# A change to a kernel

A Trainium2 kernel in raw Bass. Each change is traced through the code before it is run; then its result is given, and at the end why.

## The inputs

From the reference program:

~~~python
kernel_name = 'mk_metaformer_d2_conv_nchw1024_r4_f7f9a3'
~~~

The reference program's inputs, by name, type and shape:

~~~text
x: float32 [32, 256, 14, 14]
L0_conv_c1_centroids: float32 [64, 16, 4]
L0_conv_c1_lut: float32 [64, 16, 64]
L0_conv_c1_invt: float32 []
L0_conv_c2_centroids: float32 [64, 16, 9]
L0_conv_c2_lut: float32 [64, 16, 64]
L0_conv_c2_invt: float32 []
L0_conv_c3_centroids: float32 [16, 16, 4]
L0_conv_c3_lut: float32 [16, 16, 256]
L0_conv_c3_invt: float32 []
L0_conv_bn1_g: float32 [64]
L0_conv_bn1_b: float32 [64]
L0_conv_bn2_g: float32 [64]
L0_conv_bn2_b: float32 [64]
L0_conv_bn3_g: float32 [256]
L0_conv_bn3_b: float32 [256]
L0_ffn_router_w: float32 [32, 256]
L0_ffn_expert_weights: float32 [32, 256, 256]
L1_conv_W1: float32 [8, 16, 256]
L1_conv_b1: float32 [8, 16]
L1_conv_W2: float32 [8, 256, 16]
L1_conv_b2: float32 [8, 256]
L1_conv_Wg: float32 [8, 256]
L1_conv_bg: float32 [8]
L1_ffn_Wm: float32 [256, 256]
L1_ffn_bm: float32 [256]
L1_ffn_expert_emb: float32 [32, 16]
L1_ffn_W1: float32 [16, 32, 128]
L1_ffn_b1: float32 [16, 128]
L1_ffn_W2: float32 [16, 128, 32]
L1_ffn_b2: float32 [16, 32]
L1_ffn_Wo: float32 [256, 256]
L1_ffn_bo: float32 [256]
~~~

## The kernel

This version passes the check below. Parts that the changes do not touch are left out, as marked.

~~~python
from contextlib import ExitStack
import concourse.bass as bass
from concourse import mybir
F32 = mybir.dt.float32
F32R = mybir.dt.float32r
U32 = mybir.dt.uint32
ALU = mybir.AluOpType
ACT = mybir.ActivationFunctionType
AX = mybir.AxisListType
B, C, HH = 32, 256, 14
HW = HH * HH
IMGS = 2
CH = IMGS * HW
T = B // IMGS
SUB = 98
NSUB = CH // SUB
# ... lines 17 to 20 left out
E0 = 32
NH, NE, HD, HID = 8, 16, 32, 128
NEG = -3.0e38
EPS_LN_C, EPS_LN_T = 1e-6, 1e-5
def wait(eng, sem, value):
    if not (isinstance(value, int) and value <= 0):
        eng.wait_ge(sem, value)
def staged(eng, front, back, count=T, slots=1, late=None):
    def step(s, i=0):
        for k in range(slots):
            for lag, part in enumerate((front, back, late)):
                t = s - lag
                if part is not None and (t >= 0 if isinstance(i, int) else True) and t < count:
                    part(k, i * 2 + t, i + t // 2, t % 2)
# ... lines 35 to 46 left out
def build(nc, x, c1T, c2T, c3T, invts, lut1, lut2, lut3, bn1, bn2, bn3, routerT, w_moe,
          se_w1T, se_b1, se_w2T, se_b2, se_wgT, se_bg, wm, bm, emb, w1, b1, w2, b2, wo, bo, out):
    with ExitStack() as ctx:
        def sb(name, shape, dt=F32):
            return ctx.enter_context(nc.sbuf_tensor(name, shape, dt))
        def sem(name):
            return nc.alloc_semaphore(name=name)
# ... lines 54 to 61 left out
        V = sb("V", [128, 2, T, CH])
# ... lines 63 to 66 left out
        xs, vv = xv[:, 0], xv[:, 1]
        sq = sb("sq", [128, 2, CH])
        rs = sb("rs", [128, CH])
# ... lines 70 to 82 left out
        mean_w = sb("mean_w", [128, 128])
        ident = sb("ident", [128, 128])
# ... lines 85 to 108 left out
        eps_t = sb("eps_t", [128, 1])
        ps_ctx = ctx.enter_context(ExitStack())
        psMO = ps_ctx.enter_context(nc.psum_tensor("psMO", [128, 2, 512], F32))
        psN = ps_ctx.enter_context(nc.psum_tensor("psN", [128, 2, 512], F32))
        ps4 = ps_ctx.enter_context(nc.psum_tensor("ps4", [128, 4, 512], F32))
        psM, psO = psMO[:, 0], psMO[:, 1]
# ... lines 115 to 245 left out
        class Centroids:
# ... lines 247 to 259 left out
            def scale(self, eng):
# ... lines 261 to 295 left out
        class Norm:
# ... lines 297 to 300 left out
                    sem(f"{name}_{x}") for x in ("mean", "dev", "sqr", "var", "log", "rstd", "done"))
# ... lines 302 to 309 left out
            def act_square(self, eng, t, d):
                wait(eng, self.dev, t + 1)
                eng.activation(sq[:], d, ACT.Square).then_inc(self.sqr, 1)
            def pe_var(self, eng, t):
                wait(eng, self.sqr, t + 1)
                for h in range(2):
                    m = eng.matmul(self.bank[:, 0:CH], mean_w[:], sq[:, h], start=(h == 0), stop=(h == 1))
                m.then_inc(self.var, 1)
            def act_rstd(self, eng, t):
                wait(eng, self.var, t + 1)
                wait(eng, self.done, t)
                eng.activation(rs[:], self.bank[:, 0:CH], ACT.Ln, bias=self.eps[:, 0:1]).then_inc(self.log, 1)
                wait(eng, self.log, t + 1)
                eng.activation(rs[:], rs[:], ACT.Exp, scale=-0.5).then_inc(self.rstd, 1)
            def dve_norm(self, eng, t, d, dst):
                wait_alone(eng, self.rstd, t + 1)
                return eng.tensor_tensor(dst, d, rs[:].unsqueeze(1).to_broadcast([128, 2, CH]), ALU.mult)
        def bn_coefs(name, halves, P, gb):
            s = sem(f"{name}_bn")
            with nc.Block() as block:
                @block.vector
                def _(eng):
# ... lines 332 to 341 left out
                    eng.tensor_tensor(bnb[0:P, 0:halves], g[:, :, 1], bnt[0:P, 0:halves], ALU.subtract).then_inc(s, 1)
                @block.scalar
                def _(eng):
                    eng.wait_ge(s, 1)
                    eng.activation(bnt[0:P, 0:halves], aggr[0:P, 0:halves, 1], ACT.Ln,
                                   bias=eps_t[0:P, 0:1]).then_inc(s, 1)
                    eng.wait_ge(s, 2)
                    eng.activation(bnt[0:P, 0:halves], bnt[0:P, 0:halves], ACT.Exp, scale=-0.5).then_inc(s, 1)
# ... lines 350 to 353 left out
        def amm8(name, first, KP, which, lut_s, blocks, mask, Y, SR):
            per = 64 // blocks
            with phase() as c2:
                def sb2(n, shape, dt=F32):
                    return c2.enter_context(nc.sbuf_tensor(f"{name}_{n}", shape, dt))
# ... lines 359 to 378 left out
                S = {x: sem(f"{name}_{x}") for x in (
                    "wr", "one", "full", "frow", "xsum", "mean", "dev", "sqr", "sqs", "var", "ln", "rstd", "nrm", "vr", "nsc", "max",
                    "tr", "nmt", "sc", "exp", "z", "lz", "rec", "bc", "mul", "look", "lut", "out", "st")}
                ld = [sem(f"{name}_ld{u}") for u in range(3)]
                def live(c):
                    return 0 <= c < T
                with nc.Block() as block:
                    @block.sync
                    def _(eng):
                        if not first:
                            pad_store(eng, (0,))
                        for t in range(T):
                            if first:
                                if t == 2:
                                    constants_sync(eng)
                                wait(eng, S["dev"], t - 1)
# ... lines 395 to 415 left out
                    def _(eng):
# ... lines 417 to 427 left out
                        for s in range(T):
                            if first:
                                u = s % 2
                                wait(eng, ld[u], (s // 2 + 1) * 32)
                                wait(eng, S["mean"], s)
# ... lines 433 to 435 left out
                                wait(eng, S["sqr"], s + 1)
                                wait(eng, S["var"], s)
                                eng.tensor_tensor(qh[:], sq[:, 0], sq[:, 1], ALU.add).then_inc(S["sqs"], 1)
                                wait(eng, S["rstd"], s + 1)
                                eng.tensor_tensor(V[:, :, s], V[:, :, s], rs[:].unsqueeze(1).to_broadcast([128, 2, CH]),
                                                  ALU.mult).then_inc(S["nrm"], 1)
                                wait(eng, S["nrm"], s + 1)
                                wait(eng, S["nsc"], (s - 1) * NSUB * 2)
                                eng.tensor_copy(vr[:, u], V[:, :, s]).then_inc(S["vr"], 1)
# ... lines 445 to 450 left out
                    def _(eng):
# ... lines 452 to 533 left out
                        for s in range(T + 4):
# ... lines 535 to 539 left out
                            if first and live(n):
                                wait(eng, S["xsum"], n + 1)
                                wait(eng, S["lz"], n - 2)
                                eng.matmul(psM[:, 0:CH], mean_w[:], xh[:], start=True, stop=True).then_inc(S["mean"], 1)
# ... lines 544 to 556 left out
                            if first and live(n):
                                wait(eng, S["sqs"], n + 1)
                                eng.matmul(psM[:, 0:CH], mean_w[:], qh[:], start=True, stop=True).then_inc(S["var"], 1)
# ... lines 560 to 578 left out
                            if live(f):
# ... lines 580 to 582 left out
                                mm.then_inc(S["tr"], 1)
                    @block.vector
                    def _(eng):
                        def negmax(f, sub):
                            if sub == 0:
                                wait(eng, S["tr"], f)
                            for bank in range(2):
# ... lines 590 to 597 left out
                                eng.tensor_reduce(dst, src, AX.X, ALU.max, negate=True).then_inc(S["max"], 1)
                        def weigh(l, r):
# ... lines 600 to 602 left out
                            eng.tensor_tensor(at8[:, js], exs[:, l % 2, js], ps4[:, :, 0:CH], ALU.mult).then_inc(S["mul"], 1)
# ... lines 604 to 622 left out
                        for s in range(T + 5):
# ... lines 624 to 626 left out
                            if first and live(n):
                                wait(eng, S["mean"], n + 1)
                                eng.tensor_tensor(V[:, :, n], xs[:, n % 2], psM[:, 0:CH].unsqueeze(1).to_broadcast([128, 2, CH]),
                                                  ALU.subtract).then_inc(S["dev"], 1)
# ... lines 631 to 645 left out
                    def _(eng):
                        def expo(m, r):
# ... lines 648 to 650 left out
                            eng.activation(exs[:, m % 2, 4 * r:4 * r + 4], ps4[:, :, 0:CH], ACT.Exp).then_inc(S["exp"], 1)
# ... lines 652 to 655 left out
                        for s in range(T + 4):
# ... lines 657 to 659 left out
                            if first and live(n):
                                wait(eng, S["dev"], n + 1)
                                wait(eng, S["sqs"], n)
                                eng.activation(sq[:], V[:, :, n], ACT.Square).then_inc(S["sqr"], 1)
                            if live(l - 1):
# ... lines 665 to 668 left out
                                eng.activation(Y[:, l - 1], psO[:, 0:HALF], ACT.Copy).then_inc(S["out"], 1)
                            if first and live(n):
                                wait(eng, S["var"], n + 1)
                                wait(eng, S["nrm"], n)
                                eng.activation(rs[:], psM[:, 0:CH], ACT.Ln, bias=eps_c[:, 0:1]).then_inc(S["ln"], 1)
                                wait(eng, S["ln"], n + 1)
                                eng.activation(rs[:], rs[:], ACT.Exp, scale=-0.5).then_inc(S["rstd"], 1)
                            if live(m):
                                expo(m, 1)
                            if live(m):
                                wait(eng, S["z"], m + 1)
                                eng.activation(rzb[:], psM[:, 0:CH], ACT.Ln).then_inc(S["lz"], 1)
                            if live(f):
                                wait(eng, S["tr"], f + 1)
# ... lines 683 to 687 left out
                                eng.activation(dst, src, ACT.Copy).then_inc(S["nmt"], 1)
                            if live(m):
                                wait(eng, S["lz"], m + 1)
                                eng.activation(rzb[:], rzb[:], ACT.Exp, scale=-1.0).then_inc(S["rec"], 1)
        def bn_pairs(name, gb):
            s = sem(f"{name}_bn")
            with nc.Block() as block:
                @block.tensor
                def _(eng):
                    eng.wait_ge(s, 1)
                    eng.matmul(psM[:, 0:2], pair_w[:], aggr[:, 0], start=True, stop=True).then_inc(s, 1)
                @block.vector
                def _(eng):
# ... lines 701 to 703 left out
                    eng.tensor_copy(aggr[:, 1], psM[:, 0:2]).then_inc(s, 1)
# ... lines 705 to 712 left out
                    eng.tensor_tensor(bnb[:, 0:1], gb[:, 1:2], bnt[:, 0:1], ALU.subtract).then_inc(s, 1)
                @block.scalar
                def _(eng):
                    eng.wait_ge(s, 4)
                    eng.activation(bnt[:, 1:2], bnt[:, 1:2], ACT.Ln, bias=eps_t[:, 0:1]).then_inc(s, 1)
                    eng.wait_ge(s, 5)
                    eng.activation(bnt[:, 1:2], bnt[:, 1:2], ACT.Exp, scale=-0.5).then_inc(s, 1)
# ... lines 720 to 724 left out
        s_pad0, s_pad, s_padst = sem("s_pad0"), sem("s_pad"), [sem(f"s_padst{q}") for q in range(PQ)]
# ... lines 726 to 737 left out
        def pad_fill(eng):
            for q in range(PQ):
                eng.wait_ge(s_pad0, q + 1)
                for t in range(q * TQ, (q + 1) * TQ):
                    m = eng.activation(ypad[:, t, 1:1 + HH, 1:1 + HH], YA[:, t].rearrange("p (r w) -> p r w", r=HH), ACT.Relu,
                                       bias=bnb[:, 0:1], scale=bns[:, 0:1])
# ... lines 744 to 748 left out
        with phase() as c2:
            def sb2(n, shape, dt=F32):
                return c2.enter_context(nc.sbuf_tensor(f"c_{n}", shape, dt))
# ... lines 752 to 762 left out
            S = {x: sem(f"c_{x}") for x in (
# ... lines 764 to 766 left out
            with nc.Block() as block:
# ... lines 768 to 783 left out
                def _(eng):
                    for s in range(T + 4):
# ... lines 786 to 839 left out
                        if live(f):
# ... lines 841 to 843 left out
                            mm.then_inc(S["tr"], 1)
# ... lines 845 to 853 left out
                def _(eng):
                    def negmax(f, b):
                        wait(eng, S["nsc"], f * 2 + b + 1)
                        if b == 0:
                            wait(eng, S["tr"], f)
# ... lines 859 to 872 left out
                    for s in range(T + 5):
# ... lines 874 to 879 left out
                        if live(l):
                            wait(eng, S["bc"], l + 1)
                            wait(eng, S["lut"], l)
                            eng.tensor_tensor(at4[:], exs[:, l % 2], ps4[:, :, 0:HALF], ALU.mult).then_inc(S["mul"], 1)
# ... lines 884 to 886 left out
                def _(eng):
                    for s in range(T + 4):
                        n, f, m, l = s, s - 1, s - 2, s - 3
                        if live(m):
                            wait(eng, S["sc"], m + 1)
                            wait(eng, S["mul"], m - 1)
                            eng.activation(exs[:, m % 2], ps4[:, :, 0:HALF], ACT.Exp).then_inc(S["exp"], 1)
                        if live(n):
                            wait(eng, S["sc"], n - 2)
                            wait(eng, S["yr"], n - 2)
                            eng.activation(y[:, n % 3], YB[:, n], ACT.Relu, bias=bnb[:, 0:1], scale=bns[:, 0:1]).then_inc(S["y"], 1)
                        if live(l - 1):
                            wait(eng, S["lut"], l)
                            eng.activation(OUT[:, :, l - 1], psMO[:, :, 0:CH], ACT.Copy).then_inc(S["out"], 1)
                        if live(f):
                            wait(eng, S["tr"], f + 1)
                            eng.activation(nmT[:], psN[:, 0, 0:CH], ACT.Copy).then_inc(S["nmt"], 1)
                        if live(m):
                            wait(eng, S["z"], m + 1)
                            eng.activation(rzb[:], psN[:, 1, 0:HALF], ACT.Ln).then_inc(S["lz"], 1)
                            wait(eng, S["lz"], m + 1)
                            eng.activation(rzb[:], rzb[:], ACT.Exp, scale=-1.0).then_inc(S["rec"], 1)
# ... lines 909 to 911 left out
        Q = {k: sem(f"q_{k}") for k in ("w", "wo", "set", "hi", "mm1", "gel", "put", "got", "acc", "rt")}
        q_wst = sem("q_wst")
        q_ex = [sem(f"q_ex{a}") for a in range(2)]
        q_stk = [sem(f"q_stk{a}") for a in range(2)]
        q_wb = [sem(f"q_wb{a}") for a in range(3)]
        q_st = [sem(f"q_st{a}") for a in range(2)]
# ... lines 918 to 927 left out
        def sbd(name, shape, dt=F32):
            return d_ctx.enter_context(nc.sbuf_tensor(name, shape, dt))
# ... lines 930 to 933 left out
        GC = 2
        NGR = T // GC
        GS = GC * NSUB
        XB = 5
        r_ctx = ExitStack()
        def sbr(name, shape, dt=F32):
            return r_ctx.enter_context(nc.sbuf_tensor(name, shape, dt))
        router_s = sbr("router_s", [128, 2, E0])
        before = sbr("before", [SUB, SUB])
        before_r = sbr("before_r", [SUB, SUB], F32R)
        iota_i = sbr("iota_i", [SUB, E0 + TILES + 1], U32)
        rev = sbr("rev", [SUB, E0])
        tiles_f = sbr("tiles_f", [E0, TILES])
        expert_f = sbr("expert_f", [E0, 1])
        xnb = sbr("xnb", [SUB, XB, NSUB, C])
        dl = sbr("dl", [SUB, GS, E0])
        exa = sbr("exa", [SUB, GS, E0])
        am = sbr("am", [SUB, GS, E0])
        sc2 = sbr("sc2", [SUB, GS, E0])
        MK = sbr("MK", [SUB, 2, GS, E0])
        MS = sbr("MS", [SUB, GS, E0], F32R)
        MM = sbr("MM", [SUB, 2, GS, E0])
        mx = sbr("mx", [SUB, 6, GS])
        sl = sbr("sl", [SUB, 2, GS])
        rows_s = sbr("rows_s", [SUB, 2, E0])
        st = sbr("st", [E0, 2, 3])
        col = sbr("col", [E0, 8])
        vec = sbr("vec", [E0, 3])
# ... lines 962 to 971 stand in the diff
        d_sc = [sem(f"d_sc{b}") for b in range(XB)]
        def freed_by(e):
            last = 0
            for h in range(2):
                lo, hi = max(512 * e, T * CH * h), min(512 * e + 512, T * CH * (h + 1))
                if lo < hi:
                    last = max(last, (hi - 1 - T * CH * h) // CH + 1)
            return last
        def of_chunk(t):
            return V[:, :, t]
        with nc.Block() as block:
            @block.sync
            def _(eng):
                eng.dma_start(router_s[:], routerT.rearrange("(h p) e -> p h e", p=128)).then_inc(D["w"], 16)
                todo = sorted(range(E0), key=lambda e: (freed_by(e), e))
                def weights(chunks):
                    while todo and freed_by(todo[0]) <= chunks:
                        e = todo.pop(0)
                        wait(eng, D["pre"], freed_by(e))
                        eng.dma_start(w_moe_s[:, 512 * e:512 * e + 512].rearrange("p (h c) -> p h c", h=2),
                                      w_moe[e].rearrange("(h p) c -> p h c", p=128)).then_inc(D["wm"], 16)
                for t in range(T):
                    wait(eng, D["x1"], t - 1)
                    for h in range(2):
                        eng.dma_start(xs[:, t % 2, h].rearrange("p (b w) -> p b w", b=IMGS), x_v[t, :, h]).then_inc(d_ld[t % 2], 16)
# ... lines 997 to 1000 left out
            def _(eng):
                eng.memset(before[:], 1.0).then_inc(D["set"], 1)
# ... lines 1003 to 1006 left out
                eng.memset(owned[:], 0.0).then_inc(D["set"], 1)
                eng.wait_ge(D["set"], 2)
                eng.affine_select(out=before[:], in_=before[:], compare_op=ALU.is_ge, fill=0.0, base=-1,
                                  pattern=[[1, SUB]], channel_multiplier=-1).then_inc(D["set"], 1)
# ... lines 1011 to 1013 left out
                eng.wait_ge(D["set"], 3)
                eng.tensor_copy(before_r[:], before[:]).then_inc(D["const"], 1)
                eng.wait_ge(s_zf, ZQ * 16)
                for t in range(T):
                    wait(eng, D["slot"], t // GC + 1)
                    wait(eng, D["ev"], 2 * (t + 1))
                    for s in range(NSUB):
                        for j in range(2):
                            eng.indirect_dma_start(
                                xg_d.ap(), bass.IndirectOffsetOnAxis(ap=SLOT[:, t * NSUB + s, j:j + 1], axis=0),
                                xnb[:, t % XB, s], None).then_inc(d_sc[t % XB], 16)
                for b in range(XB):
                    eng.wait_ge(d_sc[b], (T - b + XB - 1) // XB * 16 * NSUB * 2)
            @block.vector
            def _(eng):
                count = [0]
                def step(ins):
                    ins.then_inc(D["chain"], 1)
                    count[0] += 1
                    eng.wait_ge(D["chain"], count[0])
                def many(i):
                    return mx[:, i].unsqueeze(2).to_broadcast([SUB, GS, E0])
                def residual_in(t):
                    for h in range(2):
                        m = eng.scalar_tensor_tensor(out=pre[t % 2][:, h], in0=OUT[:, h, t], scalar=bns[:, h:h + 1],
                                                     in1=V[:, h, t], op0=ALU.mult, op1=ALU.add)
                    m.then_inc(D["pre"], 1)
                def residual(t):
# ... lines 1042 to 1063 stand in the diff
                    step(eng.scalar_tensor_tensor(out=am[:], in0=dl[:], scalar=0.0, in1=revb, op0=ALU.is_equal, op1=ALU.mult))
                    step(eng.tensor_reduce(mx[:, 1], am[:], AX.X, ALU.max))
                    step(eng.tensor_tensor(MK[:, 0], am[:], many(1), ALU.is_equal))
                    step(eng.scalar_tensor_tensor(out=sc2[:], in0=MK[:, 0], scalar=NEG, in1=dl[:], op0=ALU.mult, op1=ALU.add))
                def second_best(g):
                    wait(eng, D["e2"], g)
                    eng.tensor_reduce(mx[:, 2], sc2[:], AX.X, ALU.max).then_inc(D["top"], 1)
                    eng.wait_ge(D["top"], g + 1)
                    step(eng.tensor_tensor(am[:], sc2[:], many(2), ALU.is_equal))
                    step(eng.tensor_tensor(am[:], am[:], revb, ALU.mult))
                    step(eng.tensor_reduce(mx[:, 3], am[:], AX.X, ALU.max))
                    step(eng.tensor_tensor(MK[:, 1], am[:], many(3), ALU.is_equal))
                    wait(eng, D["rank"], g)
                    eng.tensor_tensor(MS[:], MK[:, 0], MK[:, 1], ALU.add).then_inc(D["mask"], 1)
                def grow(g):
                    old, new = st[:, g % 2], st[:, (g + 1) % 2]
                    eng.tensor_tensor(vec[:, 0:1], old[:, 0:1], old[:, 2:3], ALU.add)
                    eng.scalar_tensor_tensor(out=vec[:, 1:2], in0=old[:, 1:2], scalar=float(ROWS), in1=old[:, 2:3],
                                             op0=ALU.mult, op1=ALU.add)
                    wait(eng, D["tot"], g + 1)
                    step(eng.tensor_tensor(new[:, 0:1], old[:, 0:1], tot_ps, ALU.add))
                    step(eng.tensor_scalar(col[:, 0:1], new[:, 0:1], 1.0 / ROWS, (ROWS - 1) / (2.0 * ROWS), ALU.mult, ALU.add))
                    step(eng.tensor_scalar(col[:, 1:2], col[:, 0:1], 8388608.0, None, ALU.add))
                    step(eng.tensor_scalar(new[:, 1:2], col[:, 1:2], -8388608.0, None, ALU.add))
                    step(eng.tensor_tensor(col[:, 2:3], new[:, 1:2], old[:, 1:2], ALU.subtract))
                    eng.tensor_scalar(rhs_n[:], before[0:E0, 0:E0], col[:, 2:3], old[:, 1:2], ALU.mult, ALU.add).then_inc(D["rhsn"], 1)
                def place(g):
# ... lines 1091 to 1095 left out
                    eng.tensor_tensor(rhs_v[:], ident[0:E0, 0:E0].unsqueeze(1).to_broadcast([E0, 3, E0]),
                                      vec[:].unsqueeze(2).to_broadcast([E0, 3, E0]), ALU.mult).then_inc(D["rhsv"], 1)
                    step(eng.tensor_tensor(col[:, 4:5], col[:, 3:4], col[:, 2:3], ALU.add))
                    step(eng.scalar_tensor_tensor(out=col[:, 6:7], in0=col[:, 2:3], scalar=1.0, in1=vec[:, 2:3],
                                                  op0=ALU.min, op1=ALU.mult))
                    step(eng.tensor_tensor(new[:, 2:3], old[:, 2:3], col[:, 6:7], ALU.add))
                def slots(g):
                    pos = psP[0:SUB, 0:GS * E0].rearrange("p (s e) -> p s e", e=E0)
                    def row(i):
                        return rows_s[:, i].unsqueeze(1).to_broadcast([SUB, GS, E0])
                    wait(eng, D["rowv"], g + 1)
                    wait(eng, D["rank"], g + 1)
                    step(eng.tensor_tensor(am[:], pos, row(0), ALU.is_ge))
                    step(eng.tensor_tensor(am[:], am[:], row(1), ALU.mult))
                    step(eng.tensor_tensor(am[:], am[:], pos, ALU.add))
                    step(eng.tensor_tensor(MM[:], MK[:], am[:].unsqueeze(1).to_broadcast([SUB, 2, GS, E0]), ALU.mult))
                    step(eng.tensor_reduce(sl[:], MM[:], AX.X, ALU.add))
                    part = slice(g * GS, (g + 1) * GS)
                    eng.tensor_copy(SLOT[:, part].rearrange("p s j -> p j s"), sl[:]).then_inc(D["slot"], 1)
                def shares(g):
                    part = slice(g * GS, (g + 1) * GS)
                    wait(eng, D["exp"], g + 1)
                    wait(eng, D["e2"], g + 1)
                    step(eng.tensor_reduce(mx[:, 4], exa[:], AX.X, ALU.add))
                    step(eng.reciprocal(P12[:, part, 0], mx[:, 4]))
                    eng.tensor_tensor(P12[:, part, 1], mx[:, 5], P12[:, part, 0], ALU.mult)
                    step(eng.scalar_tensor_tensor(out=owned[:], in0=tiles_f[:], scalar=col[:, 3:4], in1=owned[:],
                                                  op0=ALU.is_lt, op1=ALU.add))
# ... lines 1124 to 1144 stand in the diff
                        shares(g - 1)
                    if not placing and g >= 0:
                        best(g)
                        second_best(g)
                shares(NGR - 1)
                eng.tensor_scalar(owned[:], owned[:], -1.0, float(NGR), ALU.mult, ALU.add).then_inc(D["own"], 1)
                eng.wait_ge(D["eid"], 1)
                eng.tensor_copy(EID[:], psP[0:1, 0:TILES])
            @block.scalar
            def _(eng):
                def relu(t):
                    wait(eng, D["pre"], t + 1)
# ... lines 1157 to 1195 stand in the diff
                        wait(eng, D["top"], g + 1)
# ... lines 1197 to 1230 stand in the diff
                def totals(g):
                    wait(eng, D["mask"], g + 1)
                    wait(eng, D["slot"], g)
                    for k in range(GS):
                        m = eng.matmul(tot_ps, MS[:, k].bitcast(F32), ones_c[0:SUB], start=(k == 0), stop=(k == GS - 1))
                    m.then_inc(D["tot"], 1)
                def next_tile(g):
                    wait(eng, D["rhsn"], g + 1)
                    eng.matmul(nb_ps, rhs_n[:], ones_c[0:E0], start=True, stop=True).then_inc(D["nb"], 1)
                def ranks(g):
                    wait(eng, D["rhsv"], g + 1)
                    eng.matmul(psP[0:SUB, 0:GS * E0], before_r[:], MS[:].rearrange("p s e -> p (s e)"), start=True, stop=False)
                    for k in range(GS - 1):
                        eng.matmul(psP[0:SUB, (k + 1) * E0:GS * E0], ones_r[0:SUB, 0:SUB],
                                   MS[:, k].unsqueeze(1).to_broadcast([SUB, GS - 1 - k, E0]), start=False, stop=False)
                    eng.matmul(psP[0:SUB, 0:GS * E0], ones_f[0:E0, 0:SUB],
                               rhs_v[:, 0].unsqueeze(1).to_broadcast([E0, GS, E0]), start=False, stop=True).then_inc(D["rank"], 1)
# ... lines 1248 to 1255 stand in the diff
                    if 0 <= f < T:
# ... lines 1257 to 1272 stand in the diff
        X = {k: sem(f"x_{k}") for k in ("tr", "ev", "mm", "y")}
        x_ld = [sem(f"x_ld{u}") for u in range(2)]
        x_st = [sem(f"x_st{u}") for u in range(2)]
        PAIRS = TILES // 2
        xr = vv[:].rearrange("p u h c -> p (u h c)")[:, 0:4 * C].rearrange("p (u r c) -> p u r c", u=2, r=2)
        xt = xs[:].rearrange("p u h c -> p (u h c)")[:, 0:4 * C].rearrange("p (u r c) -> p u r c", u=2, r=2)
        yr = [b[:].rearrange("p h c -> p (h c)")[:, 0:2 * C] for b in (ex, sq)]
        with nc.Block() as block:
            @block.sync
            def _(eng):
                def front(k, t, n, u):
                    wait(eng, X["tr"], t - 1)
                    eng.dma_start(xr[:, u], xg_d.ap()[at_chunk(t, 2 * ROWS)].rearrange("(r p) c -> p r c", p=ROWS)).then_inc(x_ld[u], 16)
                staged(eng, front, None, PAIRS, 1)
            @block.tensor
            def _(eng):
                def front(k, t, n, u):
                    wait_alone(eng, x_ld[u], (n + 1) * 16)
                    wait_alone(eng, X["ev"], t - 1)
                    for r in range(2):
                        for h in range(2):
                            m = eng.transpose(psS[:, u, (2 * r + h) * 128:(2 * r + h + 1) * 128],
                                              xr[:, u, r, h * 128:(h + 1) * 128], ident[:])
                    m.then_inc(X["tr"], 1)
                def experts_of(tiles):
                    return nc.values_load_multi_w_load_instructions(
                        EID[:, tiles], [mybir.EngineType.PE], min_val=0, max_val=E0 - 1)[1]
                def back(t, u, experts):
                    wait(eng, X["ev"], t + 1)
                    wait(eng, X["y"], t - 1)
# ... lines 1303 to 1306 left out
                    m.then_inc(X["mm"], 1)
# ... lines 1308 to 1323 left out
            def _(eng):
                def front(k, t, n, u):
                    wait(eng, X["tr"], t + 1)
                    wait(eng, X["mm"], t - 1)
                    eng.activation(xt[:, u].rearrange("p r c -> p (r c)"), psS[:, u], ACT.Copy).then_inc(X["ev"], 1)
                def late(k, t, n, u):
                    wait(eng, X["y"], t + 1)
# ... lines 1331 to 1336 left out
            def _(eng):
                def back(k, t, n, u):
                    wait(eng, X["mm"], t + 1)
                    wait(eng, x_st[u], n * 16)
                    eng.tensor_copy(yr[u], psZ[:, u]).then_inc(X["y"], 1)
# ... lines 1342 to 1348 left out
        def early_tile(i):
            src = rz[:].rearrange("p h c -> p (h c)") if i < 0 else BIG[:, 2 * T * CH + 4 * CH:]
            at_ = max(i, 0) * 512
# ... lines 1352 to 1365 left out
        def route(eng, r, steps):
            L = lambda i: route_tile(r, i)
            S_ = lambda i: rs16[:, i]
            many = lambda i: rs16[:, i].unsqueeze(2).to_broadcast([SUB, NSUB * NH, NE])
# ... lines 1370 to 1413 left out
        def route_store(eng, r, use):
            wait(eng, Q["got"], use + 1)
            for c, at_, off, n in GATE_STORES[r]:
                eng.dma_start(wt_d.ap()[c].rearrange("h e n -> (h e) n")[:, at_:at_ + n], wts[:, off:off + n]).then_inc(q_wst, 16)
        H = {k: sem(f"h_{k}") for k in ("w", "set", "scl", "w0", "y", "tr", "x2", "mean1", "dev1", "sq1", "var1", "log1", "rstd1", "n1",
# ... lines 1419 to 1421 left out
        h_g = [sem(f"h_g{b}") for b in range(GB)]
        f_hst = sem("f_hst")
        f_wst = [sem(f"f_wst{u}") for u in range(2)]
# ... lines 1425 to 1452 left out
        psL, psE = ps4[0:SUB, 2], ps4[:, 3]
# ... lines 1454 to 1461 left out
        with nc.Block() as block:
            @block.sync
            def _(eng):
# ... lines 1465 to 1468 left out
                eng.wait_ge(H["set"], 1)
# ... lines 1470 to 1494 left out
            def _(eng):
                eng.memset(embd[:], 0.0).then_inc(H["set"], 1)
                eng.iota(rev_i[:], pattern=[[-1, NE]], base=NE, channel_multiplier=0).then_inc(Q["set"], 1)
                eng.wait_ge(Q["set"], 1)
                eng.tensor_copy(rev16[:], rev_i[:]).then_inc(Q["set"], 1)
                eng.memset(foldm[:], 0.0).then_inc(Q["set"], 1)
                for r in range(4):
                    eng.wait_ge(Q["set"], r + 3)
                    eng.affine_select(out=foldm[:], in_=foldm[:], compare_op=ALU.not_equal, fill=1.0,
                                      base=-32 * r, pattern=[[-1, HD]], channel_multiplier=1).then_inc(Q["set"], 1)
# ... lines 1505 to 1511 left out
                def split(c):
# ... lines 1513 to 1516 left out
                    eng.tensor_tensor(hs_r[:, 1], hs[:, c % 2], hs_r[:, 0].bitcast(F32), ALU.subtract).then_inc(H["lo"], 1)
# ... lines 1518 to 1524 left out
            def _(eng):
# ... lines 1526 to 1534 left out
                def add_experts(c):
                    wait(eng, H["tr"], c + 1)
                    eng.tensor_tensor(V[:, :, c], V[:, :, c], psN[:, :, 0:CH], ALU.add).then_inc(H["x2"], 1)
                def deviation_1(c):
                    wait(eng, H["mean1"], c + 1)
                    eng.tensor_tensor(OUT[:, :, c], V[:, :, c], both(psM[:, 0:CH]), ALU.subtract).then_inc(H["dev1"], 1)
                def normalise_1(c):
                    wait(eng, H["rstd1"], c + 1)
                    eng.tensor_tensor(OUT[:, :, c], OUT[:, :, c], both(rs[:]), ALU.mult).then_inc(H["n1"], 1)
                    wait(eng, H["n1"], c + 1)
                    eng.tensor_reduce(YS[:, c], OUT[:, :, c].rearrange("p h (b w) -> p h b w", b=IMGS), AX.X, ALU.add).then_inc(H["ys"], 1)
                def gate_max(c):
                    wait(eng, H["gate"], c + 1)
                    eng.tensor_reduce(gs[:, 0:1], gate_ps, AX.X, ALU.max, negate=True).then_inc(H["max"], 1)
# ... lines 1549 to 1569 left out
                def deviation_2(c):
                    wait(eng, H["mean2"], c + 1)
                    wait(eng, H["lin"], c - 1)
                    eng.tensor_tensor(vv[:, c % 2], V[:, :, c], both(psO[:, 0:CH]), ALU.subtract).then_inc(H["dev2"], 1)
                def normalise_2(c):
                    wait(eng, H["rstd2"], c + 1)
                    eng.tensor_tensor(vv[:, c % 2], vv[:, c % 2], both(rs2), ALU.mult).then_inc(H["n2"], 1)
                def choose(c):
                    lgs = psL.rearrange("p (s e) -> p s e", e=NE)
                    wait(eng, H["lgd"], c + 1)
                    eng.tensor_reduce(mxf[:], lgs, AX.X, ALU.max).then_inc(H["mx"], 1)
                    wait(eng, H["mx"], c + 1)
                    wait(eng, H["exp"], c)
                    eng.tensor_tensor(dlf[:], lgs, mxf[:].unsqueeze(2).to_broadcast([SUB, NSUB * NH, NE]),
                                      ALU.subtract).then_inc(H["dl"], 1)
# ... lines 1585 to 1587 left out
                for s in range(1, T + 7):
# ... lines 1589 to 1613 left out
                    if s in (4, 5):
                        eng.wait_ge(Q["hi"], 1)
                        rows = slice(32 if s == 4 else 96, 64 if s == 4 else 128)
                        eng.tensor_tensor(w1_r[rows], w1_s[rows], w1_r[rows].bitcast(F32), ALU.subtract).then_inc(Q["hi"], 1)
                        eng.wait_ge(Q["set"], 2)
# ... lines 1619 to 1624 left out
            def _(eng):
                def weigh_first(c):
                    wait(eng, h_g[c % GB], (c // GB + 1) * 16 * NSUB * 2)
                    wait(eng, H["tr"], c - 1)
# ... lines 1629 to 1631 left out
                def square_1(c):
                    wait(eng, H["dev1"], c + 1)
                    wait(eng, H["var1"], c)
                    eng.activation(sq[:], OUT[:, :, c], ACT.Square).then_inc(H["sq1"], 1)
                def square_2(c):
                    wait(eng, H["dev2"], c + 1)
                    wait(eng, H["var2"], c)
                    eng.activation(sq2[:], vv[:, c % 2], ACT.Square).then_inc(H["sq2"], 1)
                def inverse_1(c):
                    wait(eng, H["var1"], c + 1)
                    wait(eng, H["n1"], c)
                    eng.activation(rs[:], psM[:, 0:CH], ACT.Ln, bias=eps_c[:, 0:1]).then_inc(H["log1"], 1)
                    wait(eng, H["log1"], c + 1)
                    eng.activation(rs[:], rs[:], ACT.Exp, scale=-0.5).then_inc(H["rstd1"], 1)
                def inverse_2(c):
                    wait(eng, H["var2"], c + 1)
                    wait(eng, H["n2"], c)
                    eng.activation(rs2, psO[:, 0:CH], ACT.Ln, bias=eps_t[:, 0:1]).then_inc(H["log2"], 1)
                    wait(eng, H["log2"], c + 1)
                    eng.activation(rs2, rs2, ACT.Exp, scale=-0.5).then_inc(H["rstd2"], 1)
                def heads(c):
                    wait(eng, H["lin"], c + 1)
                    wait(eng, H["lo"], c - 1)
                    wait(eng, H["lgd"], c - 1)
# ... lines 1656 to 1658 left out
                def gate_exp(c):
                    wait(eng, H["max"], c + 1)
                    eng.activation(gate[:, 0], gate_ps, ACT.Exp, bias=gs[:, 0:1], accum_out=gs[:, 1:2]).then_inc(H["gexp"], 1)
                    eng.activation(hid[:], hid_ps, ACT.Relu, bias=b1t[:, 0:1]).then_inc(H["hid"], 1)
                def gate_turned(c):
                    wait(eng, H["gtr"], c + 1)
                    eng.activation(gT[:], gt_ps, ACT.Copy).then_inc(H["gt"], 1)
                def sigmoid_exp(c):
                    wait(eng, H["w2"], c + 1)
                    wait(eng, H["sig"], 2 * c)
                    eng.activation(sg[:], sg_ps.rearrange("p (h b) -> p h b", h=2), ACT.Exp, scale=-1.0).then_inc(H["sgx"], 1)
                def weights_exp(c):
                    wait(eng, H["dl"], c + 1)
                    wait(eng, f_wst[c % 2], c // 2 * 16)
                    eng.activation(exf[:, c % 2], dlf[:], ACT.Exp).then_inc(H["exp"], 1)
# ... lines 1674 to 1696 left out
            def _(eng):
                def turn(c):
                    wait(eng, H["x2"], c)
                    for s in range(NSUB):
                        if s % 2 == 0:
                            wait(eng, H["y"], 2 * c + s // 2 + 1)
                        for h in range(2):
                            m = eng.transpose(psN[:, h, s * SUB:(s + 1) * SUB], yn[:, c % 2, s, h * 128:(h + 1) * 128],
                                              ident[0:SUB, 0:SUB])
                    m.then_inc(H["tr"], 1)
# ... lines 1707 to 1737 left out
                def gate_turn(c):
                    wait(eng, H["div"], 2 * c + 2)
                    wait(eng, H["hid"], c + 1)
                    eng.transpose(gt_ps, gate[:, 1], ident[0:IMGS, 0:IMGS]).then_inc(H["gtr"], 1)
# ... lines 1742 to 1759 left out
                def logits(c):
                    wait(eng, H["hs"], c + 1)
                    wait(eng, H["dl"], c)
                    for s in range(NSUB):
                        for m_ in range(2):
                            dst = psL[:, s * HE + m_ * 64:s * HE + m_ * 64 + 64]
                            m = eng.matmul(dst, hs[:, c % 2, m_, s * SUB:(s + 1) * SUB],
                                           embd[:].rearrange("p a e -> p (a e)"), start=True, stop=True)
                    m.then_inc(H["lgd"], 1)
# ... lines 1769 to 1869 left out
        with nc.Block() as block:
# ... lines 1871 to 1955 left out
            def _(eng):
                eng.preload_act_table_set("gelu_and_others")
                for m in range(4 * NG):
# ... lines 1959 to 1961 left out
                    eng.activation(hid[:, m % 8], psA[m % 3][:], ACT.Gelu,
                                   bias=b1_s[:, m % 16:m % 16 + 1]).then_inc(Q["gel"], 1)
# ... lines 1964 to 2051 left out
~~~

## The check

Each version is built for the chip and then run in the instruction-level simulator with its race detector on. The run must end, and the outputs must be finite and agree with the reference within bounds. A version can fail by a data race, a semaphore race, a deadlock, NaN or inf, wrong values, a read of memory that it has not written, or a refusal by the build. The simulator fills memory that was never written with NaN and refuses most reads of bytes that still belong to an earlier tile.

## Change 1, to the kernel above

~~~diff
--- before.py
+++ after.py
@@ -962,10 +962,19 @@
         rhs_n = sbr("rhs_n", [E0, E0])
         rhs_v = sbr("rhs_v", [E0, 3, E0])
         owned = sbr("owned", [E0, TILES])
+        EM = E0 + 1
+        router_c = sbr("router_c", [128, 2, EM])
+        neg_mean = sbr("neg_mean", [SUB, T, NSUB])
+        sq_sum = sbr("sq_sum", [SUB, T, NSUB])
+        rstd = sbr("rstd", [SUB, T, NSUB])
+        shift = sbr("shift", [SUB, T, NSUB])
+        lgs = sbr("lgs", [SUB, GS, E0])
         pre = [at[:], rz[:]]
         psL, psP = psN[:, 0], psN[:, 1]
+        psLG = [psL, psM]
+        unused = vv[0:SUB].rearrange("p u h c -> p (u h c)")[:, 0:NSUB * C].rearrange("p (k c) -> p k c", k=NSUB)
         tot_ps, nb_ps, rows_ps = psP[0:E0, 480:481], psP[0:E0, 481:482], psP[0:SUB, 288:288 + 2 * E0]
-        D = {k: sem(f"d_{k}") for k in ("w", "set", "const", "pre", "relu", "x1", "mean", "dev", "sqr", "var", "log", "rstd", "nrm",
+        D = {k: sem(f"d_{k}") for k in ("w", "set", "const", "pre", "relu", "x1", "mean", "sqr", "log", "rstd", "shift", "lgs", "wmean", "wc",
                                         "tr", "lgd", "ev", "dl", "exp", "top", "e2", "mask", "tot", "rank", "rhsn", "nb", "rhsv", "rows",
                                         "rowv", "slot", "own", "eid", "chain", "wm")}
         d_ld = [sem(f"d_ld{u}") for u in range(2)]
@@ -1042,22 +1051,27 @@
                     wait(eng, d_ld[t % 2], (t // 2 + 1) * 32)
                     wait(eng, D["relu"], t + 1)
                     eng.tensor_tensor(of_chunk(t), xs[:, t % 2], pre[t % 2], ALU.add).then_inc(D["x1"], 1)
-                def deviation(t):
-                    wait(eng, D["mean"], t + 1)
-                    wait(eng, D["lgd"], t - 1)
-                    eng.tensor_tensor(vv[:, t % 2], of_chunk(t), psM[:, 0:CH].unsqueeze(1).to_broadcast([128, 2, CH]),
-                                      ALU.subtract).then_inc(D["dev"], 1)
-                def normalise(t):
-                    wait(eng, D["rstd"], t + 1)
-                    eng.tensor_tensor(vv[:, t % 2], vv[:, t % 2], rs[:].unsqueeze(1).to_broadcast([128, 2, CH]),
-                                      ALU.mult).then_inc(D["nrm"], 1)
+                def centre_router():
+                    eng.wait_ge(D["wmean"], 1)
+                    eng.tensor_tensor(router_c[:, :, 0:E0], router_s[:], psO[:, 0:E0].unsqueeze(1).to_broadcast([128, 2, E0]), ALU.subtract)
+                    eng.tensor_copy(router_c[:, :, E0], mean_w[:, 0:2]).then_inc(D["wc"], 1)
+                def logits(t):
+                    return psLG[t % 2][0:SUB, 0:NSUB * EM].rearrange("p (s e) -> p s e", e=EM)
+                def means(f):
+                    wait(eng, D["lgd"], f + 1)
+                    eng.tensor_scalar(neg_mean[:, f], logits(f)[:, :, E0], -1.0, None, ALU.mult).then_inc(D["mean"], 1)
+                def shifts(n):
+                    wait(eng, D["rstd"], n + 1)
+                    at_ = n % GC * NSUB
+                    eng.tensor_tensor(shift[:, n], neg_mean[:, n], rstd[:, n], ALU.mult).then_inc(D["shift"], 1)
+                    eng.tensor_tensor(lgs[:, at_:at_ + NSUB], logits(n)[:, :, 0:E0],
+                                      rstd[:, n].unsqueeze(2).to_broadcast([SUB, NSUB, E0]), ALU.mult).then_inc(D["lgs"], 1)
                 revb = rev[:].unsqueeze(1).to_broadcast([SUB, GS, E0])
-                lgs = psL[0:SUB, 0:GS * E0].rearrange("p (s e) -> p s e", e=E0)
                 def best(g):
-                    wait(eng, D["lgd"], GC * (g + 1))
+                    wait(eng, D["lgs"], GC * (g + 1))
                     wait(eng, D["exp"], g)
-                    step(eng.tensor_reduce(mx[:, 0], lgs, AX.X, ALU.max))
-                    eng.tensor_tensor(dl[:], lgs, many(0), ALU.subtract).then_inc(D["dl"], 1)
+                    step(eng.tensor_reduce(mx[:, 0], lgs[:], AX.X, ALU.max))
+                    eng.tensor_tensor(dl[:], lgs[:], many(0), ALU.subtract).then_inc(D["dl"], 1)
                     eng.wait_ge(D["dl"], g + 1)
                     if g == 0:
                         eng.wait_ge(D["const"], 1)
@@ -1124,21 +1138,22 @@
                     step(eng.scalar_tensor_tensor(out=owned[:], in0=tiles_f[:], scalar=col[:, 4:5], in1=owned[:],
                                                   op0=ALU.is_ge, op1=ALU.add))
                 residual_in(0)
+                centre_router()
                 for s in range(T + GC + 1):
-                    f, n = s - 2, s - 1
+                    f, n = s - 1, s - 2
                     g, placing = (s - 1) // GC - 1, s % GC == 0
-                    if 0 <= f < T:
-                        normalise(f)
-                    if 0 <= n < T:
-                        deviation(n)
                     if placing and g >= 0:
                         grow(g)
                     if s < T:
                         residual(s)
+                    if 0 <= n < T:
+                        shifts(n)
                     if placing and g >= 0:
                         place(g)
                     if s + 1 < T:
                         residual_in(s + 1)
+                    if 0 <= f < T:
+                        means(f)
                     if placing and g >= 0:
                         slots(g)
                     if not placing and g > 0:
@@ -1157,39 +1172,42 @@
                     for h in range(2):
                         m = eng.activation(pre[t % 2][:, h], pre[t % 2][:, h], ACT.Relu, bias=bnb[:, h:h + 1])
                     m.then_inc(D["relu"], 1)
+                def in_bank(t, k):
+                    return ps4[0:SUB, 2 * (t % 2) + k // 2, k % 2 * C:k % 2 * C + C]
+                def squares(f):
+                    wait(eng, D["mean"], f + 1)
+                    wait(eng, D["tr"], 2 * (f + 1))
+                    for k in range(NSUB):
+                        m = eng.activation(unused[:, k], in_bank(f, k), ACT.Square, bias=neg_mean[:, f, k:k + 1],
+                                           accum_out=sq_sum[:, f, k:k + 1])
+                    m.then_inc(D["sqr"], 1)
                 def inverse(n):
-                    wait(eng, D["var"], n + 1)
-                    wait(eng, D["nrm"], n)
-                    eng.activation(rs[:], psO[:, 0:CH], ACT.Ln, bias=eps_t[:, 0:1]).then_inc(D["log"], 1)
+                    wait(eng, D["sqr"], n + 1)
+                    eng.activation(rstd[:, n], sq_sum[:, n], ACT.Ln, bias=eps_t[0:SUB, 0:1], scale=1.0 / C).then_inc(D["log"], 1)
                     wait(eng, D["log"], n + 1)
-                    eng.activation(rs[:], rs[:], ACT.Exp, scale=-0.5).then_inc(D["rstd"], 1)
-                def evacuate(f, k):
-                    if k == 0:
-                        wait(eng, d_sc[f % XB], f // XB * 16 * NSUB * 2)
-                    wait(eng, D["tr"], 2 * f + k + 1)
-                    eng.activation(xnb[:, f % XB, 2 * k:2 * k + 2].rearrange("p s c -> p (s c)"),
-                                   ps4[0:SUB, 2 * (f % 2) + k], ACT.Copy).then_inc(D["ev"], 1)
+                    eng.activation(rstd[:, n], rstd[:, n], ACT.Exp, scale=-0.5).then_inc(D["rstd"], 1)
+                def evacuate(n):
+                    wait(eng, d_sc[n % XB], n // XB * 16 * NSUB * 2)
+                    wait(eng, D["shift"], n + 1)
+                    for k in range(NSUB):
+                        m = eng.activation(xnb[:, n % XB, k], in_bank(n, k), ACT.Identity, bias=shift[:, n, k:k + 1],
+                                           scale=rstd[:, n, k:k + 1])
+                        if k % 2 == 1:
+                            m.then_inc(D["ev"], 1)
                 relu(0)
                 for s in range(T + GC + 1):
-                    f, n = s - 2, s - 1
+                    f, n = s - 1, s - 2
                     g, placing = (s - 1) // GC - 1, s % GC == 0
                     if 0 <= n < T:
-                        wait(eng, D["dev"], n + 1)
-                        wait(eng, D["var"], n)
-                        eng.activation(sq[:], vv[:, n % 2], ACT.Square).then_inc(D["sqr"], 1)
-                    if 0 <= f < T:
-                        evacuate(f, 0)
-                    if placing and 0 <= n < T:
                         inverse(n)
+                        evacuate(n)
                     if placing and g >= 0:
                         wait(eng, D["rows"], g + 1)
                         eng.activation(rows_s[:].rearrange("p i e -> p (i e)"), rows_ps, ACT.Copy).then_inc(D["rowv"], 1)
                     if s + 1 < T:
                         relu(s + 1)
                     if 0 <= f < T:
-                        evacuate(f, 1)
-                    if not placing and 0 <= n < T:
-                        inverse(n)
+                        squares(f)
                     if not placing and g >= 0:
                         wait(eng, D["dl"], g + 1)
                         eng.activation(exa[:], dl[:], ACT.Exp).then_inc(D["exp"], 1)
@@ -1197,34 +1215,25 @@
                         eng.activation(mx[:, 5], mx[:, 2], ACT.Exp).then_inc(D["e2"], 1)
             @block.tensor
             def _(eng):
-                def mean(t):
-                    wait(eng, D["x1"], t + 1)
-                    wait(eng, D["dev"], t)
+                def router_mean():
                     for h in range(2):
-                        m = eng.matmul(psM[:, 0:CH], mean_w[:], V[:, h, t], start=(h == 0), stop=(h == 1))
-                    m.then_inc(D["mean"], 1)
-                def variance(n):
-                    wait(eng, D["sqr"], n + 1)
-                    wait(eng, D["log"], n)
-                    for h in range(2):
-                        m = eng.matmul(psO[:, 0:CH], mean_w[:], sq[:, h], start=(h == 0), stop=(h == 1))
-                    m.then_inc(D["var"], 1)
+                        m = eng.matmul(psO[:, 0:E0], mean_w[:], router_s[:, h], start=(h == 0), stop=(h == 1))
+                    m.then_inc(D["wmean"], 1)
                 def turn(f, half):
                     if half == 0:
-                        wait(eng, D["nrm"], f + 1)
+                        wait(eng, D["x1"], f + 1)
                         wait(eng, D["ev"], 2 * (f - 1))
-                        if f % GC == 0:
-                            wait(eng, D["dl"], f // GC)
+                        wait(eng, D["lgs"], f - 1)
                     for k in (2 * half, 2 * half + 1):
                         cols = slice(k * SUB, (k + 1) * SUB)
                         for h in range(2):
                             m = eng.transpose(ps4[0:SUB, 2 * (f % 2) + k // 2, (k % 2) * C + h * 128:(k % 2) * C + h * 128 + 128],
-                                              vv[:, f % 2, h, cols], ident[:])
+                                              V[:, h, f, cols], ident[:])
                         if k % 2 == 1:
                             m.then_inc(D["tr"], 1)
-                        at_ = (f % GC * NSUB + k) * E0
+                        at_ = k * EM
                         for h in range(2):
-                            m = eng.matmul(psL[0:SUB, at_:at_ + E0], vv[:, f % 2, h, cols], router_s[:, h],
+                            m = eng.matmul(psLG[f % 2][0:SUB, at_:at_ + EM], V[:, h, f, cols], router_c[:, h],
                                            start=(h == 0), stop=(h == 1))
                     if half == 1:
                         m.then_inc(D["lgd"], 1)
@@ -1248,8 +1257,10 @@
                     eng.matmul(rows_ps, ones_f[0:E0, 0:SUB], rhs_v[:, 1:3].rearrange("p i e -> p (i e)"),
                                start=True, stop=True).then_inc(D["rows"], 1)
                 eng.wait_ge(D["w"], 16)
+                router_mean()
+                eng.wait_ge(D["wc"], 1)
                 for s in range(T + GC + 1):
-                    f, n = s - 2, s - 1
+                    f = s - 1
                     g, placing = (s - 1) // GC - 1, s % GC == 0
                     if placing and g >= 0:
                         totals(g)
@@ -1257,16 +1268,10 @@
                         turn(f, 0)
                     if placing and g >= 0:
                         next_tile(g)
-                    if placing and 0 <= n < T:
-                        variance(n)
+                    if 0 <= f < T:
+                        turn(f, 1)
                     if placing and g >= 0:
                         ranks(g)
-                    if 0 <= f < T:
-                        turn(f, 1)
-                    if not placing and 0 <= n < T:
-                        variance(n)
-                    if s < T:
-                        mean(s)
                 eng.wait_ge(D["own"], 1)
                 eng.matmul(psP[0:1, 0:TILES], expert_f[:], owned[:], start=True, stop=True).then_inc(D["eid"], 1)
         r_ctx.close()
~~~

### Trace

1. The diff, hunk by hunk.
 - Buffers: adds `router_c`, `neg_mean`, `sq_sum`, `rstd`, `shift` and `lgs` (SBUF). `psLG = [psL, psM]` names two banks, and `unused` is a view of `vv`. Semaphores `dev`, `var`, `nrm` go; `shift`, `lgs`, `wmean`, `wc` come.
 - Vector functions: `deviation` and `normalise` become `centre_router`, `means` and `shifts`; `best` reads SBUF `lgs`.
 - Vector loop: `f = s-1`, `n = s-2`, new order.
 - Scalar: `squares`, `inverse` on [98,4], and `evacuate` with Identity.
 - Tensor: `router_mean`; `turn` reads V, writes ps4 and `psLG[f%2]`; `mean` and `variance` go.
 - Tensor loop: `turn(f, 1)` now stands before `ranks(g)`.

2. Algebra. `mean_w` as lhsT over both halves gives the channel mean of each router column in `psO[:, 0:32]`, on every partition. Subtracting it makes x·(w − w̄) equal (x − mean)·w. Column 32 is filled from `mean_w[:, 0:2]`, which has 1/C in both halves, so logit column 32 is the token mean. `neg_mean` negates it. Square with that bias, accumulated over 256 channels, then `scale=1.0 / C` and bias `eps_t`, is the variance plus 1e-5, the old epsilon. Identity with `scale=rstd` and `shift = neg_mean*rstd` gives (x − mean)·rstd. Logits are multiplied by `rstd` in `shifts`. The result is the old one up to fp32 rounding; a near-tie in routing is the only exposure.

3. Shapes and operands. `logits(t)` covers 4·33 = 132 columns of one bank. `logits(f)[:, :, E0]` and `neg_mean[:, f]` are both [98,4]. The matmul takes V [128,98] and `router_c[:, h]` [128,33]. The transpose puts [98,128] at `(k%2)*256 + h*128`, and `in_bank` reads bank `2*(t%2)+k//2` at `k%2*256`: the same bytes. Every vector instruction has at most one PSUM tensor input, as the Trainium skill's PSUM page requires. `unused` takes 1024 of 2·2·392 = 1568 elements. Bias and scale are [98,1], on the same partitions as the data.

4. Start. `router_mean` follows `eng.wait_ge(D["w"], 16)`. `centre_router` waits `wmean` 1, which covers its reads of both psO and `router_s`. PE waits `wc` 1 before using `router_c`. Does `wc`, on the copy only, cover the subtraction before it? Both run on the vector engine, whose queue the Trainium skill calls strict FIFO, and the second follows the first's flush; both writes are in place. psO is not touched again in this block.

5. Logit banks. `turn(f)` waits `D["lgs"]` for f−1, so `shifts(f-2)` has read `psLG[f%2]`. For f=2 it needs lgs 1, from `shifts(0)`. `means(0)` came before that on the same queue. While PE writes bank f%2, the vector engine can only be in `shifts(f-1)` or `means(f-1)`, on the other bank. `means(f)` waits lgd f+1, incremented by the last matmul of half 1. psP is a third bank. No collision. The group for each k closes before the next starts, so `start=True` clearing bits over the bank harms no open sum.

6. ps4. `turn(f)` waits ev 2(f−1). `evacuate(n)` increments twice, on k=1 and k=3, so for f=2 a value of 2 means chunk 0 is fully evacuated. `squares(0)` reads the same banks earlier on the scalar engine, and its completion is behind `sqr`, then `rstd`, then `shift`, before the evacuation starts. `squares(f)` waits tr 2(f+1): all transposes have landed, and the logit matmul following the k=3 increment goes to `psLG`, not ps4.

7. Same-engine reads. Ln reads `sq_sum` after sqr n+1; the increment is on k=3, after earlier k in FIFO order. Exp waits `log`. `evacuate(n)` reads `rstd` after `shift` n+1, which the vector engine gives only after waiting rstd n+1. `shifts(n)` reads its own `neg_mean`, ordered through mean → sqr → rstd. `squares(f+1)` rewrites `unused` only after `inverse(f)` waited sqr f+1 in the same step. No race.

8. `lgs` slots. `best(0)` is at s=3, when `shifts(0)` (s=2) and `shifts(1)` (s=3, earlier in the step) are done: lgs = 2 = GC·1. `shifts(2)` at s=4 overwrites slots 0..3 after `best(0)` waited chain and dl. s=17: g=7, `shifts(15)` gives 16, and `best(7)` waits 16. s=18 then places group 7. The removed PE wait on `dl` protected PSUM logits, now covered by `D["lgs"]`.

9. Deadlock, at placing step s=4 (g=0, f=3, n=2).
 - PE: totals(0) waits mask 1 from s=3. turn(3,0) needs x1 4 (s=3), ev 4 (chunks 0 and 1, s≤3) and lgs 2 (s=3). next_tile waits rhsn from grow(0); turn(3,1) adds no wait; ranks waits rhsv from place(0).
 - Vector: grow(0) needs tot, residual(4) needs relu 5 (scalar at s=3), shifts(2) needs rstd 3. place(0) comes next; its left-out lines 1091 to 1095 do not depend on anything the new order holds back in view. residual_in(5), then means(3) waits lgd 4, then slots(0) waits rank and rowv.
 - Scalar: inverse(2) needs sqr 3 (s=3), evacuate(2) needs shift 3 from the vector engine before place, rowv follows rows, relu(5) needs pre 6, and squares(3) needs mean 4.
 There is no cycle. Could means(3) starve rowv? The scalar copy precedes `relu` and `squares`, and waits only for PE's ranks and rows, behind turn(3,1), which waits on nothing later. Closed.

10. First and last trips. s=0: residual(0) needs relu(0), issued before the loop. s=1: turn(0) waits x1 1, ev −2 and lgs −1, the latter two skipped. s=16: turn(15), means(15), squares(15). s=17: inverse, shifts and evacuate of 15. At s=18 neither f nor n is live.

11. `xnb`. evacuate(5) at s=7 waits d_sc[0] ≥ 128, chunk 0's 8 scatters, released by slots(0) at s=4 and ev 2. evacuate(9) at s=11 needs chunk 4, placed by slots(2) at s=8. evacuate(15) at s=17 needs chunk 10 in slot 0, placed by slots(5) at s=14. The ring is deep enough.

12. Removed names. `dev`, `var`, `nrm` are used in no printed line of this block after the change. `sq`, `rs` are unused here. `xs` loads still wait x1. `vv` is touched only by the scalar engine until the next block loads `xr`.

13. Budget. Growth per partition is 264 + 4·... = 264 + 4·256 + 1024 = 2312 bytes. Correction of the middle term: neg_mean, sq_sum, rstd and shift are 64 fp32 each, 256 bytes, so 1024 stands. One semaphore is added net. Neither total can be formed from the printed lines; both stay small residual risks.

14. Weighing. No fault was found. The riskiest new access is PE writing `psLG[f % 2]` two chunks after the vector reads, closed by `wait(eng, D["lgs"], f - 1)`. Remaining doubts are routing rounding and unseen budgets. The forecast is a pass.

Verdict before the run: it passes the check (chance of passing: 84 in 100).

### Result

The version passed the check. It also gave the right result on a Trainium2 chip.

## Why change 1 passed

A near version failed with a data race:

~~~text
PsumBankConflict: PSUM bank conflict (core 0): DVE READ(psN) and the earlier PE WRITE(psN) both use PSUM bank 2, partitions 0-31, and nothing orders them: the earlier instruction is PE instruction #3278 and engine DVE is only synchronized with PE instructions through #3266.
Prior Instruction I-8770 :  PE Matmult out=[dt.float32@psN_set+198:[[1024, 98], [1, 33]]] in=[dt.float32@router_c_set+33:[[66, 128], [1, 33]], dt.float32@V_set+6860:[[12544, 128], [1, 98]]] start_tensor_calc=False stop_tensor_calc=True tile_size=(128, 128) tile_position=(0, 0) 
[cut]
~~~

From that version to this one (the hunks that bear on the fault; one other is left out):

~~~diff
--- before.py
+++ after.py
@@ -969,9 +969,11 @@
         rstd = sbr("rstd", [SUB, T, NSUB])
         shift = sbr("shift", [SUB, T, NSUB])
+        lgs = sbr("lgs", [SUB, GS, E0])
         pre = [at[:], rz[:]]
         psL, psP = psN[:, 0], psN[:, 1]
         psLG = [psL, psM]
+        unused = vv[0:SUB].rearrange("p u h c -> p (u h c)")[:, 0:NSUB * C].rearrange("p (k c) -> p k c", k=NSUB)
         tot_ps, nb_ps, rows_ps = psP[0:E0, 480:481], psP[0:E0, 481:482], psP[0:SUB, 288:288 + 2 * E0]
-        D = {k: sem(f"d_{k}") for k in ("w", "set", "const", "pre", "relu", "x1", "mean", "sqr", "log", "rstd", "shift", "wmean", "wc",
+        D = {k: sem(f"d_{k}") for k in ("w", "set", "const", "pre", "relu", "x1", "mean", "sqr", "log", "rstd", "shift", "lgs", "wmean", "wc",
                                         "tr", "lgd", "ev", "dl", "exp", "top", "e2", "mask", "tot", "rank", "rhsn", "nb", "rhsv", "rows",
                                         "rowv", "slot", "own", "eid", "chain", "wm")}
@@ -1054,23 +1056,21 @@
                     eng.tensor_tensor(router_c[:, :, 0:E0], router_s[:], psO[:, 0:E0].unsqueeze(1).to_broadcast([128, 2, E0]), ALU.subtract)
                     eng.tensor_copy(router_c[:, :, E0], mean_w[:, 0:2]).then_inc(D["wc"], 1)
-                def logits(g):
-                    return psLG[g % 2][0:SUB, 0:GS * EM].rearrange("p (s e) -> p s e", e=EM)
+                def logits(t):
+                    return psLG[t % 2][0:SUB, 0:NSUB * EM].rearrange("p (s e) -> p s e", e=EM)
                 def means(f):
                     wait(eng, D["lgd"], f + 1)
-                    at_ = f % GC * NSUB
-                    eng.tensor_scalar(neg_mean[:, f], logits(f // GC)[:, at_:at_ + NSUB, E0], -1.0, None, ALU.mult).then_inc(D["mean"], 1)
+                    eng.tensor_scalar(neg_mean[:, f], logits(f)[:, :, E0], -1.0, None, ALU.mult).then_inc(D["mean"], 1)
                 def shifts(n):
                     wait(eng, D["rstd"], n + 1)
+                    at_ = n % GC * NSUB
                     eng.tensor_tensor(shift[:, n], neg_mean[:, n], rstd[:, n], ALU.mult).then_inc(D["shift"], 1)
+                    eng.tensor_tensor(lgs[:, at_:at_ + NSUB], logits(n)[:, :, 0:E0],
+                                      rstd[:, n].unsqueeze(2).to_broadcast([SUB, NSUB, E0]), ALU.mult).then_inc(D["lgs"], 1)
                 revb = rev[:].unsqueeze(1).to_broadcast([SUB, GS, E0])
                 def best(g):
-                    wait(eng, D["lgd"], GC * (g + 1))
-                    wait(eng, D["rstd"], GC * (g + 1))
+                    wait(eng, D["lgs"], GC * (g + 1))
                     wait(eng, D["exp"], g)
-                    lgs = logits(g)[:, :, 0:E0]
-                    scale = rstd[:, GC * g:GC * g + GC].rearrange("p t k -> p (t k)").unsqueeze(2).to_broadcast([SUB, GS, E0])
-                    step(eng.tensor_reduce(mx[:, 0], lgs, AX.X, ALU.max))
-                    step(eng.tensor_tensor(dl[:], lgs, many(0), ALU.subtract))
-                    eng.tensor_tensor(dl[:], dl[:], scale, ALU.mult).then_inc(D["dl"], 1)
+                    step(eng.tensor_reduce(mx[:, 0], lgs[:], AX.X, ALU.max))
+                    eng.tensor_tensor(dl[:], lgs[:], many(0), ALU.subtract).then_inc(D["dl"], 1)
                     eng.wait_ge(D["dl"], g + 1)
                     if g == 0:
@@ -1224,6 +1224,5 @@
                         wait(eng, D["x1"], f + 1)
                         wait(eng, D["ev"], 2 * (f - 1))
-                        if f % GC == 0:
-                            wait(eng, D["dl"], f // GC - 1)
+                        wait(eng, D["lgs"], f - 1)
                     for k in (2 * half, 2 * half + 1):
                         cols = slice(k * SUB, (k + 1) * SUB)
@@ -1233,7 +1232,7 @@
                         if k % 2 == 1:
                             m.then_inc(D["tr"], 1)
-                        at_ = (f % GC * NSUB + k) * EM
+                        at_ = k * EM
                         for h in range(2):
-                            m = eng.matmul(psLG[f // GC % 2][0:SUB, at_:at_ + EM], V[:, h, f, cols], router_c[:, h],
+                            m = eng.matmul(psLG[f % 2][0:SUB, at_:at_ + EM], V[:, h, f, cols], router_c[:, h],
                                            start=(h == 0), stop=(h == 1))
                     if half == 1:
~~~

The easiest place to break is PE writing logits while the vector engine reads earlier ones from the same PSUM bank. `means(f)` waits only `D["lgd"], f + 1`, so PE may already be in `turn(f + 1)`.

The near version kept a whole group in `psLG[f // GC % 2]`, so chunks 0 and 1 shared psN bank 0. Its message names a write at `psN_set+198`: 6·33, so f%2 = 1, k = 2. `V_set+6860` is 6272 + 392 + 196: h = 1, chunk 1, k = 2. If PE ids count these instructions consecutively, #3266 to #3278 is 12, exactly three k's of two transposes and two matmuls, so #3266 is the last matmul of chunk 0, the `lgd` 1 that `means(0)` waits for. The read is cut off; it is likely `means(0)`.

Now `psLG[f % 2]` sends chunk f+1 to the other bank. `turn(f + 2)` reuses the bank only after `wait(eng, D["lgs"], f - 1)`, with its own f, hence after `shifts(f)` has copied the logits into SBUF `lgs`, which `best` then reads.

The rule, that unordered accesses by two engines to one bank and the same partitions conflict, comes from the message; that disjoint columns of the bank do not help comes from the PSUM page, which counts per bank and quadrant.

The trace in hindsight. Step 5 decided it: it named the alternating banks and `wait(eng, D["lgs"], ...)`, the protection the near version lacked. Recounted and right: 132 columns, lgs 2 at s=3, `d_sc` 128, 2312 bytes, one semaphore net.

Step 4's reason, "the second follows the first's flush; both writes are in place", is unsupported: the VectorE page says the DRAIN is not a data-visibility fence. The passes show no fault there.

Step 2 relied on the left-out fill of `mean_w`, step 9 on left-out lines of `place`, step 13 on totals not printed. The result settles the budget, deadlock and rounding doubts for these runs, including routing near-ties on the tested inputs; the chip run gave the right result too.

To carry over. When a consumer is moved to run per chunk while its producer keeps filling a PSUM bank per group, check that the next chunk's matmuls go to another bank or first wait for the consumer's read, and that a wait on the last reader guards the bank's reuse; disjoint columns do not help.
